# A change to a kernel

A Trainium2 kernel in raw Bass. Each change is traced through the code before it is run; then its result is given, and at the end why.

## The inputs

From the reference program:

~~~python
kernel_name = 'mk_conv_preact_d2_conv_nchw768_32eb48'
~~~

The reference program's inputs, by name, type and shape:

~~~text
x: float32 [2, 768, 64, 64]
L0_conv_in_proj_w: float32 [1536, 768]
L0_conv_conv_w: float32 [1536, 1, 3, 3]
L0_conv_conv_b: float32 [1536]
L0_conv_x_proj_w: float32 [56, 1536]
L0_conv_dt_w: float32 [1, 1536, 48]
L0_conv_dt_b: float32 [1, 1536]
L0_conv_A_log: float32 [1, 1536, 4]
L0_conv_D_param: float32 [1, 1536]
L0_conv_ln_g: float32 [1536]
L0_conv_ln_b: float32 [1536]
L0_conv_out_proj_w: float32 [768, 1536]
L1_conv_W_qkv: float32 [768, 768]
L1_conv_W_out: float32 [768, 768]
L1_conv_temp: float32 [12, 1]
~~~

## The kernel

This version passes the check below. Parts that the changes do not touch are left out, as marked.

~~~python
from contextlib import ExitStack
import concourse.bass as bass
from concourse import mybir
from concourse.alu_op_type import AluOpType as ALU
F32 = mybir.dt.float32
F32R = mybir.dt.float32r
ACT = mybir.ActivationFunctionType
AX = mybir.AxisListType
P = 128
EXPSET = "natural_log_exp_and_others"
SPSET = "softplus"
def wait(eng, sem, value):
    if value > 0:
        eng.wait_ge(sem, value)
# ... lines 15 to 32 left out
def group_norm_scale(vec, pe, act, nc, s, stats, nstat, tmp, psum, quad, eps, scale, bias):
    own, dev, mean_g, var_g = tmp[:, 0:2], tmp[:, 2:3], tmp[:, 3:4], tmp[:, 4:5]
    lg, half = tmp[:, 5:6], tmp[:, 6:7]
    v, p, a = s
    def vector_steps(v0, p0, a0):
        if stats is None:
            nc.vector.tensor_copy(dev, own[:, 0:1]).then_inc(v, 1)
        else:
            nc.vector.bn_aggr(own, stats.rearrange("p n s -> p (n s)")).then_inc(v, 1)
        vec.wait_ge(p, p0 + 1)
        nc.vector.tensor_copy(mean_g, psum[:, 0:1]).then_inc(v, 1)
        vec.wait_ge(v, v0 + 2)
        nc.vector.tensor_sub(dev, own[:, 0:1], mean_g).then_inc(v, 1)
        vec.wait_ge(v, v0 + 3)
        nc.vector.tensor_mul(dev, dev, dev).then_inc(v, 1)
        vec.wait_ge(v, v0 + 4)
        nc.vector.tensor_add(dev, dev, own[:, 1:2]).then_inc(v, 1)
        vec.wait_ge(p, p0 + 2)
        nc.vector.tensor_scalar(var_g, psum[:, 1:2], eps, None, ALU.add).then_inc(v, 1)
        vec.wait_ge(a, a0 + 2)
        nc.vector.tensor_mul(lg, half, half).then_inc(v, 1)
        vec.wait_ge(v, v0 + 7)
        nc.vector.tensor_mul(lg, lg, var_g).then_inc(v, 1)
        vec.wait_ge(v, v0 + 8)
        nc.vector.tensor_scalar(lg, lg, -0.5, 1.5, ALU.mult, ALU.add).then_inc(v, 1)
        vec.wait_ge(v, v0 + 9)
        nc.vector.tensor_mul(scale, lg, half).then_inc(v, 1)
        vec.wait_ge(v, v0 + 10)
        nc.vector.tensor_scalar(bias, mean_g, scale, -1.0, ALU.mult, ALU.mult).then_inc(v, 1)
    def tensor_steps(v0, p0, a0):
        pe.wait_ge(v, v0 + 1)
        nc.tensor.matmul(psum[:, 0:1], quad, own[:, 0:1], start=True, stop=True).then_inc(p, 1)
        pe.wait_ge(v, v0 + 5)
        nc.tensor.matmul(psum[:, 1:2], quad, dev, start=True, stop=True).then_inc(p, 1)
    def scalar_steps(v0, p0, a0):
        act.wait_ge(v, v0 + 6)
        nc.scalar.activation(lg, var_g, ACT.Ln).then_inc(a, 1)
        act.wait_ge(a, a0 + 1)
        nc.scalar.activation(half, lg, ACT.Exp, scale=-0.5).then_inc(a, 1)
    return vector_steps, tensor_steps, scalar_steps
GN_V, GN_P, GN_A = 11, 2, 2
def build(nc, x, win, wout, xpw, dtw, cw, cols, alog, wqkv, wo2, temp, quad_d, pick_d, sel_d, selb_d,
          ident_d, out):
    B, C, H, W = x.shape
    T = H * W
    ROWS = 8
    N = ROWS * W
    CPB = H // ROWS
    NCH = B * CPB
    XT = C // P
    K = win.shape[0]
    NT = NCH * K
    R = dtw.shape[0]
    NS = 4
    PW = W + 2
    XTR = x.rearrange("b (p t) h w -> b p t (h w)", t=XT)
    OUTR = out.rearrange("b (p t) h w -> b p t (h w)", t=XT)
    x1_d = nc.dram_tensor("x1_scratch", [B, P, XT, T], F32).ap()
    woc_d = nc.dram_tensor("wout_scratch", [XT, P, K, P], F32).ap()
    bc_d = nc.dram_tensor("bc_scratch", [NCH, 2 * NS, N], F32).ap()
    q_d = nc.dram_tensor("q_scratch", [B, XT, CPB, P, N], F32).ap()
    with ExitStack() as keep:
        def sbk(name, shape):
            return keep.enter_context(nc.sbuf_tensor(name, shape, F32))
        quad = sbk("quad", [P, P])
        gsc = sbk("gsc", [P, 2 * B])
        gbi = sbk("gbi", [P, 2 * B])
        stats1 = sbk("stats1", [P, CPB * XT, 6])
        sum1 = sbk("sum1", [P, B, CPB * XT])
        sq1 = sbk("sq1", [P, B, CPB * XT])
        gtmp = sbk("gtmp", [P, 12])
# ... lines 104 to 110 left out
def layer0(nc, g):
    (B, C, T, N, ROWS, W, CPB, NCH, XT, K, NT, R, NS, PW) = (
        g[n] for n in "B C T N ROWS W CPB NCH XT K NT R NS PW".split())
    XTR, x1_d, woc_d, bc_d = g["XTR"], g["x1_d"], g["woc_d"], g["bc_d"]
    quad, gsc, gbi, stats1, gtmp = g["quad"], g["gsc"], g["gbi"], g["stats1"], g["gtmp"]
    sum1, sq1 = g["sum1"], g["sq1"]
    DI = K * P
    with ExitStack() as ctx:
        def sb(name, shape):
            return ctx.enter_context(nc.sbuf_tensor(name, shape, F32))
        cwt = sb("conv_w", [P, K, 9])
        colt = sb("cols", [P, 5, K])
        At = sb("A", [P, K * NS])
        xpt = sb("xproj_w", [P, K, 64])
        dtt = sb("dt_w", [64 + R, DI // 2])
        bm = sb("b_m", [P, XT])
        pick = sb("pick", [P, 2])
        ident0 = sb("ident0", [P, P])
        rst = sb("token_rstd", [P, N // P])
        tst = sb("token_stats", [P, 4, N // P])
# ... lines 131 to 241 stand in the diff
        WV = sb("win_v", [P, NW * XT * P + NV * (ROWS + 2) * PW])
        WR = WV[:, 0:NW * XT * P].rearrange("p (s t q) -> p s t q", s=NW, t=XT)
        OR = sb("wout_ring", [P, NO, HALF, P])
# ... lines 245 to 252 stand in the diff
        DL = sb("delta", [P, ND, N])
        DU = sb("du", [P, N])
        SQ = sb("sq", [P, 2, N])
        LS = sb("ln_sums", [P, N])
        CT = sb("conv_part", [P, 2, N])
        RS = sb("ln_rstd", [P, N])
        XD = sb("x_dbl", [P, N])
        JK = ctx.enter_context(nc.sbuf_tensor("sq_out", [P, N], mybir.dt.bfloat16))
        ST = sb("state", [P, K, NS])
        def ps(name, shape):
            return ctx.enter_context(nc.psum_tensor(name, shape, F32))
        p_in, p_cv, p_ln, p_op = (ps("p_" + n, [P, N]) for n in "in cv ln op".split())
        p_dt, p_da = ps("p_dt", [P, 2, N]), ps("p_da", [P, 2, N])
        p_sq, p_y = (p_ln[0:32, :], p_ln[32:64, :]), (p_ln[64:96, :], p_ln[96:P, :])
        def sem(name):
            return ctx.enter_context(nc.semaphore(name))
        s_win = [sem(f"s_win{n}") for n in range(NW)]
        s_wor = [sem(f"s_wor{n}") for n in range(NO)]
        s_xin, s_bw, s_b, s_c = sem("s_xin"), sem("s_bw"), sem("s_b"), [sem("s_c0"), sem("s_c1")]
        s_gv, s_gp, s_ga, s_st = sem("s_gv1"), sem("s_gp1"), sem("s_ga1"), sem("s_st1")
        s_xs = [sem(f"s_xst{n}") for n in range(4)]
        s_xrl = [sem(f"s_xrl{n}") for n in range(NX)]
        s_xrs = [sem(f"s_xrs{n}") for n in range(NX)]
# ... lines 276 to 284 stand in the diff
        NSP = 4
        S_XP, S_LN, S_OP = (12, 13, 14), 31, 31
        S_OV = S_OP + 2
        CL = NCH - 1
# ... lines 289 to 294 stand in the diff
            i = S - lag
            return i if 0 <= i < NT else None
# ... lines 297 to 307 left out
        def half_at(S):
            c, e = divmod(S - S_OP, K)
# ... lines 310 to 312 left out
            return r if not odd and 0 <= r < XT * CL else None
        NPIECE = CPB * XT
# ... lines 315 to 327 stand in the diff
            k = c % CPB
            lo = 0 if c == 0 else (ROWS * k + 1) * W
            hi = T if k == CPB - 1 else (ROWS * (k + 1) + 1) * W
            return lo, hi
        def joint(c):
            return c % CPB == CPB - 1 and c < CL
        def joints(c):
            return max(c, 0) // CPB if not joint(c) else c // CPB + 1
# ... lines 336 to 351 left out
        def rows(ap):
            return ap.rearrange("p (r w) -> p r w", w=W)
        def load_x(eng, c):
            lo, hi = cols_of(c)
            wait(eng, s_inp, K * c)
            eng.dma_start(XN[:, :, 0:hi - lo], XTR[c // CPB, :, :, lo:hi]).then_inc(s_xin, 16)
            if joint(c):
                eng.dma_start(XN[:, :, N - W:N], XTR[c // CPB + 1, :, :, 0:W]).then_inc(s_xin, 16)
        with nc.Block() as block:
            @block.sync
            def _(sp):
                def load_win(i):
                    if i < NT:
                        wait(sp, s_inp, i - NW + 1)
                        sp.dma_start(WR[:, i % NW], g["win"][i % K]).then_inc(s_win[i % NW], 16)
                def load_wout(e):
                    if e < 2 * XT * CL + 4:
                        wait(sp, s_op, e - NO + 1)
                        m, h = divmod(e % (2 * XT), 2)
                        if e >= 2 * XT * CL:
# ... lines 372 to 388 stand in the diff
                    r = out_at(S, S_OV - 1)
                    if r is not None:
                        c, m = divmod(r, XT)
                        b, k = divmod(c, CPB)
                        if r >= NX:
                            sp.wait_ge(s_xrs[r % NX], 16 * (r // NX))
                            sp.wait_ge(s_bn, r - NX + 1)
                        sp.dma_start(XR[:, r % NX, :], XTR[b, :, m, k * N:(k + 1) * N])\
                          .then_inc(s_xrl[r % NX], 16)
                    r = out_at(S, S_OV + 2)
                    if r is not None:
                        c, m = divmod(r, XT)
                        b, k = divmod(c, CPB)
# ... lines 402 to 408 stand in the diff
                        sp.wait_ge(s_xd, c + 1)
                        sp.dma_start(bc_d[c], XD[R:R + 2 * NS, :]).then_inc(s_bw, 16)
                        sp.wait_ge(s_bw, 16 * (c + 1))
                        wait(sp, s_dbu, K * c)
                        sp.dma_start(BB[:].rearrange("p n t -> p (n t)"),
                                     bc_d[c, 0:NS].rearrange("n t -> (n t)").partition_broadcast(P))\
# ... lines 415 to 422 left out
                    if S == NT + 2:
# ... lines 424 to 426 left out
                        for m in range(4):
                            dst = WOA[:, m] if m < 2 else WOB[:, m - 2]
                            sp.dma_start(dst, woc_d[m]).then_inc(s_wol, 16)
                    if S == S_PAIR:
                        sp.wait_ge(s_op, 2 * XT * (CL - 1))
                        for m in range(XT):
                            sp.dma_start(last_x(m), XTR[B - 1, :, m, T - N:T]).then_inc(s_xll, 16)
                for e in range(SLOTS - S_OP + 1, 2 * XT * CL + 4):
                    load_wout(e)
                for r in range(XT * CL, XT * NCH):
                    sp.wait_ge(s_ov, r + 1)
# ... lines 438 to 444 stand in the diff
                    pe.wait_ge(s_xd, i // K + 1)
                    wait(pe, s_delta, i)
                    wait(pe, s_rstd, norms_before(S))
                    for h in range(2):
                        jj = (i % K) // 2
                        nc.tensor.matmul(p_dt[:, h, :], dtt[64 * h:64 * h + R, jj * P:(jj + 1) * P],
# ... lines 451 to 481 stand in the diff
                    pe.wait_ge(s_xe, c + 1)
                    nc.tensor.matmul(p_dt[:, 1, :], fold[:], XD[:], start=True, stop=True).then_inc(s_xf, 1)
                def out_proj(c, m, ks):
# ... lines 485 to 487 left out
                    if ks[0] == 0:
                        wait(pe, s_ov, r)
                    pe.wait_ge(s_wor[e % NO], 16 * (e // NO + 1))
                    for k in ks:
                        last = nc.tensor.matmul(p_op[:], OR[:, e % NO, k - h * HALF, :], ucol(c * K + k),
                                                start=(k == 0), stop=(k == K - 1))
                    if ks[-1] % HALF == HALF - 1:
# ... lines 495 to 501 stand in the diff
                            pe.wait_ge(s_tap, len(TAPS) * NT)
                        else:
                            pe.wait_ge(s_delta, NT)
                            pe.wait_ge(s_rstd, CL)
                    pe.wait_ge(s_y, K * CL + ks[-1] + 1)
                    for k in ks:
                        for m in ms:
                            w = WOA[:, m] if m < 2 else WOB[:, m - 2]
                            last = nc.tensor.matmul(last_bank(m), w[:, k, :], ucol(K * CL + k),
                                                    start=(k == 0), stop=(k == K - 1))
                            if k == K - 1:
                                last.then_inc(s_opl, 1)
                def last_out_proj(m):
                    for h in range(2):
                        e = 2 * XT * CL + 2 * (m - 4) + h
                        pe.wait_ge(s_wor[e % NO], 16 * (e // NO + 1))
                        for k in range(h * HALF, (h + 1) * HALF):
# ... lines 519 to 533 stand in the diff
                    within = new is not None and new >= K
                    inside = new is not None and to_fold is not None
# ... lines 536 to 589 left out
                    for q in range(3):
# ... lines 591 to 596 left out
                        for k in range(4 * q, 4 * q + 4):
                            h = k % 2
                            last = nc.tensor.matmul(p_dt[64 * h:64 * h + 64, 0, :], xpt[:, k, :], ucol(c * K + k),
# ... lines 600 to 608 left out
                pe.wait_ge(s_ov, XT * CL)
                last_out_proj(4)
                last_out_proj(5)
# ... lines 612 to 624 stand in the diff
                        nc.scalar.activation(o, o, ACT.Identity, bias=gbi[:, b + 1:b + 2], scale=gsc[:, b + 1:b + 2])\
                          .then_inc(s_xn, 1)
                def decay(i, n):
                    j = i % K
                    act.wait_ge(s_delta, i + 1)
                    wait(act, s_cm, NS * i + n - 1)
                    nc.scalar.activation(p_da[:, n % 2, :], DL[:, i % ND, :], ACT.Exp,
                                         scale=At[:, j * NS + n:j * NS + n + 1]).then_inc(s_da, 1)
                def keep_state(i, p):
                    act.wait_ge(s_cm, NS * i + 2 * p + 2)
                    nc.scalar.activation(ST[:, i % K, 2 * p:2 * p + 2], p_da[:, :, N - 1], ACT.Copy).then_inc(s_scp, 1)
                def product(i, n):
                    wait(act, s_conv, 2 * (i - 1) + n + 1)
                    nc.scalar.activation(rows(CT[:, n]), win_view(i, 2, 1 + n), ACT.Copy,
                                         scale=cwt[:, i % K, 7 + n:8 + n]).then_inc(s_ct, 1)
                def row_out(i):
# ... lines 641 to 647 stand in the diff
                        act.wait_ge(s_du, i - ND + 1)
                        act.wait_ge(s_da, NS * (i - ND + 1))
                    nc.scalar.activation(DL[:, i % ND, :], p_dt[:, i % 2, :], ACT.Softplus,
                                         bias=dtb[:, i % K:i % K + 1]).then_inc(s_delta, 1)
                def evacuate(i):
                    c, j = divmod(i, K)
                    k = c % CPB
                    wait(act, s_tap, len(TAPS) * (i - NV + 1))
                    wait(act, s_ct, 2 * (i - NV + 1))
                    if c > 0 and k == 0:
                        act.wait_ge(s_hout, houts(i - K))
                        nc.scalar.activation(VS[:, i % NV, 1, 1:1 + W], HA[:, j, 1], ACT.Copy).then_inc(s_hin, 1)
                    if k > 0:
                        act.wait_ge(s_hout, houts(i - K))
                        nc.scalar.activation(VS[:, i % NV, 0:2, 1:1 + W], HA[:, j], ACT.Copy)\
# ... lines 663 to 705 stand in the diff
                        norm1_shift()
                    if S == S_NORM1 + 4:
                        norm1_scale()
                    c = chunk_at(S, S_LN + 2)
                    if c is not None:
                        act.wait_ge(s_rsb, c + 1)
                        wait(act, s_oa, XT * c)
                        nc.scalar.activation(RS[:], norm_bank(c)[:, 1, :], ACT.Copy).then_inc(s_rstd, 1)
# ... lines 714 to 751 left out
                    if c is not None:
                        act.wait_ge(s_xf, c + 1)
                        nc.scalar.activation(XD[:], p_dt[:, 1, :], ACT.Copy).then_inc(s_xd, 1)
                    if S % K == 0 and S < NT:
                        load_norm(S // K)
                    c = chunk_at(S, S_LN + 1)
# ... lines 758 to 764 stand in the diff
                        nc.scalar.preload_act_table_set(SPSET)
                        softplus(pairs[0])
                        softplus(pairs[0] + 1)
                        nc.scalar.preload_act_table_set(EXPSET)
# ... lines 769 to 819 left out
                for r in range(XT * CL, XT * NCH):
                    act.wait_ge(s_ov, r + 1)
                    wait(act, s_bn, r)
                    n = (r % XT) * CPB + CPB - 1
                    nc.scalar.activation(JK[:], last_x(r % XT), ACT.Square, bias=gbi[:, B - 1:B],
# ... lines 825 to 832 stand in the diff
                        gi = G[:, y % NG]
                        pool.wait_ge(s_cm, NS * (y + 1))
                        nc.gpsimd.dma_start(gi[:, 0:2], gi[:, 2:4], accum_op=ALU.add).then_inc(s_ns1[y % NG], 16)
                    b = tile(S, L_CONV + 1)
                    if b is not None:
                        pool.wait_ge(s_ct, 2 * b + 1)
                        pool.wait_ge(s_tap, len(TAPS) * (b + 1))
                        nc.gpsimd.tensor_tensor(ucol(b), ucol(b), CT[:, 0], ALU.add).then_inc(s_conv, 1)
                        pool.wait_ge(s_ct, 2 * b + 2)
                        pool.wait_ge(s_conv, 2 * b + 1)
                        nc.gpsimd.tensor_tensor(ucol(b), ucol(b), CT[:, 1], ALU.add).then_inc(s_conv, 1)
                    if i is not None:
                        pool.wait_ge(s_delta, i + 1)
                        wait(pool, s_dbu, i)
                        nc.gpsimd.tensor_tensor(DU[:], DL[:, i % ND, :], ucol(i), ALU.mult).then_inc(s_du, 1)
                    if i is not None:
                        c = i // K
                        pool.wait_ge(s_du, i + 1)
                        wait(pool, s_y, i - NG + 1)
                        pool.wait_ge(s_b, 16 * (c + 1))
                        nc.gpsimd.tensor_tensor(G[:, i % NG], DU[:].unsqueeze(1).broadcast_to([P, NS, N]),
                                                BB[:], ALU.mult).then_inc(s_dbu, 1)
                    if y is not None:
                        pool.wait_ge(s_ns1[y % NG], 16 * (y // NG + 1))
                        nc.gpsimd.tensor_tensor(gi[:, 0], gi[:, 0], gi[:, 1], ALU.add).then_inc(s_ns2, 1)
                    if y is not None:
                        pool.wait_ge(s_ns2, y + 1)
                        pool.wait_ge(s_skip, y + 1)
                        nc.gpsimd.tensor_tensor(ucol(y), ucol(y), gi[:, 0], ALU.add).then_inc(s_y, 1)
                    i = tile(S, 0)
                    if i is not None:
                        k, j = (i // K) % CPB, i % K
                        if j < NV and k in (0, CPB - 1):
                            wait(pool, s_tap, len(TAPS) * (i - NV + 1))
                            wait(pool, s_ct, 2 * (i - NV + 1))
                            nc.gpsimd.memset(VS[:, i % NV, 0 if k == 0 else ROWS + 1, :], 0.0).then_inc(s_zero, 1)
            @block.vector
            def _(vec):
# ... lines 871 to 881 left out
                def times_c(i, n):
                    vec.wait_ge(s_scan, NS * i + n + 1)
                    vec.wait_ge(s_c[n // 2], 16 * (i // K + 1))
                    nc.vector.tensor_tensor(G[:, i % NG, n], p_da[:, n % 2, :], CB[:, n], ALU.mult).then_inc(s_cm, 1)
                def tap(i, q):
# ... lines 887 to 891 left out
                        vec.wait_ge(s_tap, len(TAPS) * i + q)
# ... lines 893 to 898 stand in the diff
                    nc.vector.scalar_tensor_tensor(rows(dst), win_view(i, dy, dx),
                                                   cwt[:, j, 3 * dy + dx:3 * dy + dx + 1],
                                                   rows(p_cv[:]), ALU.mult, ALU.add).then_inc(s_tap, 1)
                def scale_out(r):
                    vec.wait_ge(s_op, 2 * r + 2)
                    vec.wait_ge(s_rstd, r // XT + 1)
                    nc.vector.tensor_tensor(p_op[:], p_op[:], RS[:], ALU.mult).then_inc(s_oa, 1)
                def residual_add(r):
                    m = r % XT
                    vec.wait_ge(s_oa, r + 1)
                    vec.wait_ge(s_xrl[r % NX], 16 * (r // NX + 1))
                    bb, k = divmod(r // XT, CPB)
# ... lines 911 to 924 stand in the diff
                        scan(a, 1)
# ... lines 926 to 951 left out
                    if c is not None:
# ... lines 953 to 957 left out
                        nc.vector.tensor_scalar(tst[:, 3, :], tcol(c, 5), -0.5, 1.5, ALU.mult, ALU.add)\
                          .then_inc(s_nt, 1)
                        vec.wait_ge(s_nt, 4 * c + 3)
                        nc.vector.tensor_tensor(rst[:], tcol(c, 4), tst[:, 3, :], ALU.mult).then_inc(s_nt, 1)
                    if b is not None:
                        for n in range(3, len(TAPS)):
                            tap(b, n)
# ... lines 965 to 971 stand in the diff
                    nc.vector.tensor_tensor(last_bank(m), last_bank(m), RS[:], ALU.mult).then_inc(s_oa, 1)
                def add_last(r):
# ... lines 974 to 980 stand in the diff
                    scale_last(r)
                    add_last(r)
def layer1(nc, g):
    (B, C, T, N, CPB, XT) = (g[n] for n in "B C T N CPB XT".split())
    x1_d, q_d, OUTR = g["x1_d"], g["q_d"], g["OUTR"]
    quad, gsc, gbi, gtmp = g["quad"], g["gsc"], g["gbi"], g["gtmp"]
    sum1, sq1 = g["sum1"], g["sq1"]
    NH = 12
# ... lines 989 to 992 left out
    with ExitStack() as ctx:
        def sb(name, shape, dtype=F32):
            return ctx.enter_context(nc.sbuf_tensor(name, shape, dtype))
        WX = sb("w_split", [P, XT, XT, 2, P], F32R)
# ... lines 997 to 1000 left out
        RX = sb("x1_ring", [P, NRX, N])
        LT = sb("logits_t", [P, N])
# ... lines 1003 to 1017 left out
        WR = RX[:].rearrange("p s n -> p (s n)")[:, 0:2 * C].rearrange("p (s q o) -> p s q o", s=2, q=XT)
# ... lines 1019 to 1022 left out
        def sem(name):
            return ctx.enter_context(nc.semaphore(name))
# ... lines 1025 to 1654 left out
def kernel(**inputs):
# ... lines 1656 to 1659 left out
    C, DI = 768, 1536
    XT, K = C // P, DI // P
    NH = a["l1_temp"].shape[0]
# ... lines 1663 to 1665 left out
    pick = np.zeros((P, 2, P), np.float32)
# ... lines 1667 to 1694 left out
~~~

## The check

Each version is built for the chip and then run in the instruction-level simulator with its race detector on. The run must end, and the outputs must be finite and agree with the reference within bounds. A version can fail by a data race, a semaphore race, a deadlock, NaN or inf, wrong values, a read of memory that it has not written, or a refusal by the build. The simulator fills memory that was never written with NaN and refuses most reads of bytes that still belong to an earlier tile.

## Change 1, to the kernel above

~~~diff
--- before.py
+++ after.py
@@ -131,111 +131,8 @@
         fold = sb("fold", [P, P])
         ones32 = sb("ones32", [P, 32])
         convb, dtb, Dp, lng, lnb = (colt[:, n, :] for n in range(5))
-        with ExitStack() as c0:
-            NXR = 4
-            xs = c0.enter_context(nc.sbuf_tensor("xstage", [P, NXR, T], F32))
-            stats0 = c0.enter_context(nc.sbuf_tensor("stats0", [P, CPB * XT, 6], F32))
-            wst = c0.enter_context(nc.sbuf_tensor("wstage", [P, K, C], F32))
-            wsg = c0.enter_context(nc.sbuf_tensor("wscaled", [P, K, C], F32))
-            avg = c0.enter_context(nc.sbuf_tensor("avg", [P, P], F32))
-            swap = c0.enter_context(nc.sbuf_tensor("swap", [P, P], F32))
-            pm = c0.enter_context(nc.psum_tensor("pm", [P, 2, 512], F32))
-            pb = c0.enter_context(nc.psum_tensor("pb", [P, 512], F32))
-            pg = c0.enter_context(nc.psum_tensor("pg", [P, 512], F32))
-            s_par = c0.enter_context(nc.semaphore("s_par"))
-            s_wst = c0.enter_context(nc.semaphore("s_wst"))
-            s_xs = [c0.enter_context(nc.semaphore(f"s_xs{n}")) for n in range(NXR)]
-            s_st = c0.enter_context(nc.semaphore("s_st"))
-            s_gv = c0.enter_context(nc.semaphore("s_gv"))
-            s_gp = c0.enter_context(nc.semaphore("s_gp"))
-            s_ga = c0.enter_context(nc.semaphore("s_ga"))
-            s_set = c0.enter_context(nc.semaphore("s_set"))
-            s_wsg = c0.enter_context(nc.semaphore("s_wsg"))
-            s_cm = c0.enter_context(nc.semaphore("s_colmean"))
-            s_bmp = c0.enter_context(nc.semaphore("s_bmp"))
-            s_cen = c0.enter_context(nc.semaphore("s_cen"))
-            s_wod = c0.enter_context(nc.semaphore("s_wod"))
-            s_A = c0.enter_context(nc.semaphore("s_A"))
-            H2 = C // 2
-            dtw2 = g["dtw"].rearrange("r (j two p) -> two r j p", two=2, p=P)
-            params = [(cwt[:], g["cw"]), (colt[:], g["cols"]), (At[:], g["alog"]),
-                      (dtt[0:R, :].rearrange("r (j p) -> r j p", p=P), dtw2[0]),
-                      (dtt[64:64 + R, :].rearrange("r (j p) -> r j p", p=P), dtw2[1]),
-                      (quad[:], g["quad_d"]), (fold[:], g["ident_d"]), (ident0[:], g["ident_d"]),
-                      (swap[0:64, :], g["ident_d"][64:P, :]), (swap[64:P, :], g["ident_d"][0:64, :])]
-            NB = T // 512
-            with nc.Block() as block:
-                @block.sync
-                def _(sp):
-                    for dst, src in params:
-                        sp.dma_start(dst, src).then_inc(s_par, 16)
-                    sp.wait_ge(s_set, 4)
-                    sp.dma_start(xpt[:, :, 0:R + 2 * NS], g["xpw"]).then_inc(s_par, 16)
-                    sp.dma_start(wst[:], g["wout"]).then_inc(s_wst, 16)
-                    for t in range(XT):
-                        wait(sp, s_st, NB * (t - NXR + 1))
-                        sp.dma_start(xs[:, t % NXR, :], XTR[0, :, t, :]).then_inc(s_xs[t % NXR], 16)
-                    sp.wait_ge(s_cen, 2 * K)
-                    for m in range(XT):
-                        sp.dma_start(woc_d[m], wsg[:, :, m * P:(m + 1) * P]).then_inc(s_wod, 16)
-                    sp.wait_ge(s_wod, 16 * XT)
-                norm_vector, norm_tensor, norm_scalar = group_norm_scale(
-                    nc.vector, nc.tensor, nc.scalar, nc, (s_gv, s_gp, s_ga), stats0, NB * XT, gtmp, pg, quad[:],
-                    1e-5, gsc[:, 0:1], gbi[:, 0:1])
-                @block.vector
-                def _(vec):
-                    nc.vector.memset(avg[:], 1.0 / DI).then_inc(s_set, 1)
-                    nc.vector.memset(ones32[:], 1.0).then_inc(s_set, 1)
-                    nc.vector.memset(pick[0:64, 0:1], 0.0)
-                    nc.vector.memset(pick[0:64, 1:2], 1.0 / (32 * DI))
-                    nc.vector.memset(pick[64:P, 0:1], 1.0 / (32 * DI))
-                    nc.vector.memset(pick[64:P, 1:2], 0.0).then_inc(s_set, 1)
-                    nc.vector.memset(xpt[:], 0.0).then_inc(s_set, 1)
-                    for t in range(XT):
-                        if t == XT - 2:
-                            vec.wait_ge(s_cm, 2)
-                            vec.wait_ge(s_wsg, K)
-                            for k in range(K):
-                                for h in range(2):
-                                    o = wsg[:, k, h * H2:(h + 1) * H2]
-                                    nc.vector.tensor_sub(o, o, pm[:, h, 0:H2]).then_inc(s_cen, 1)
-                        vec.wait_ge(s_xs[t % NXR], 16 * (t // NXR + 1))
-                        for q in range(NB):
-                            nc.vector.bn_stats(stats0[:, t * NB + q, :],
-                                               xs[:, t % NXR, q * 512:(q + 1) * 512]).then_inc(s_st, 1)
-                    vec.wait_ge(s_par, 16 * (len(params) + 1))
-                    nc.vector.tensor_add(fold[:], fold[:], swap[:]).then_inc(s_set, 1)
-                    vec.wait_ge(s_st, NB * XT)
-                    norm_vector(0, 0, 0)
-                    vec.wait_ge(s_bmp, 1)
-                    nc.vector.tensor_copy(bm[:], pb[:, 0:XT]).then_inc(s_set, 1)
-                @block.scalar
-                def _(act):
-                    nc.scalar.preload_act_table_set(EXPSET)
-                    act.wait_ge(s_par, 16 * (len(params) + 1))
-                    nc.scalar.activation(At[:], At[:], ACT.Exp).then_inc(s_A, 1)
-                    act.wait_ge(s_A, 1)
-                    nc.scalar.mul(At[:], At[:], -1.0).then_inc(s_A, 1)
-                    act.wait_ge(s_wst, 16)
-                    for k in range(K):
-                        nc.scalar.activation(wsg[:, k, :], wst[:, k, :], ACT.Copy,
-                                             scale=lng[:, k:k + 1]).then_inc(s_wsg, 1)
-                    norm_scalar(0, 0, 0)
-                @block.tensor
-                def _(pe):
-                    pe.wait_ge(s_set, 1)
-                    pe.wait_ge(s_wsg, K)
-                    for h in range(2):
-                        for k in range(K):
-                            last = nc.tensor.matmul(pm[:, h, 0:H2], avg[:], wsg[:, k, h * H2:(h + 1) * H2],
-                                                    start=(k == 0), stop=(k == K - 1))
-                        last.then_inc(s_cm, 1)
-                    for m in range(XT):
-                        for k in range(K):
-                            last = nc.tensor.matmul(pb[:, m:m + 1], wst[:, k, m * P:(m + 1) * P],
-                                                    lnb[:, k:k + 1], start=(k == 0), stop=(k == K - 1))
-                    last.then_inc(s_bmp, 1)
-                    norm_tensor(0, 0, 0)
+        H2 = C // 2
+        NB = T // 512
         NW, NO, NV, NX, NG, ND = 2, 2, 3, 2, 3, 5
         NU = 3 * K + 4
         HALF = K // 2
@@ -245,8 +142,8 @@
         VS = WV[:, NW * XT * P:].rearrange("p (s r w) -> p s r w", s=NV, r=ROWS + 2)
         HA = sb("halo", [P, K, 2, W])
         UY = sb("uy", [P, NU, N])
-        BB = sb("B_bc", [P, NS, N])
-        CB = sb("C_bc", [P, NS, N])
+        BC = sb("bc", [P, 2 * NS, N])
+        BB, CB = BC[:, 0:NS, :], BC[:, NS:2 * NS, :]
         XN = sb("xn", [P, XT, N + W])
         XR = sb("x_res", [P, NX, N])
         G = sb("g_ring", [P, NG, NS, N])
@@ -276,9 +173,9 @@
         (s_xn, s_inp, s_row, s_rowev, s_vev, s_hin, s_hout, s_tap0, s_tap, s_silu, s_xp, s_xd, s_dt,
          s_delta, s_du, s_dbu, s_da, s_scan, s_scp, s_cm, s_skip,
          s_ns2, s_y, s_sq, s_ln, s_ls, s_rsb, s_e2, s_var, s_vare, s_lv, s_rs0, s_nt,
-         s_rstd, s_op, s_ov, s_bn, s_pad, s_zero, s_oa, s_xe, s_xf, s_ct, s_conv) = (sem("q_" + n) for n in (
+         s_rstd, s_op, s_ov, s_bn, s_zero, s_oa, s_xe, s_xf, s_ct, s_conv) = (sem("q_" + n) for n in (
              "xn inp row rowev vev hin hout tap0 tap silu xp xd dt delta du dbu da "
-             "scan scp cm skip ns2 y sq ln ls rsb e2 var vare lv rs0 nt rstd op ov bn pad "
+             "scan scp cm skip ns2 y sq ln ls rsb e2 var vare lv rs0 nt rstd op ov bn "
              "zero oa xe xf ct conv").split())
         s_ns1 = [sem(f"q_ns1_{n}") for n in range(NG)]
         L_CONV, S_SP, L_CH, L_SCAN, L_Y, L_SQ = 2, 15, 16, 17, 18, 19
@@ -289,6 +186,23 @@
         S_PAIR = K * CL + L_SQ
         SLOTS = K * CL + S_LN + 3
         s_wol, s_opl, s_xll, s_xsl = sem("q_wol"), sem("q_opl"), sem("q_xll"), sem("q_xsl")
+        s_set = sem("q_set")
+        WT = UY[:, 18:36, :].rearrange("p c n -> p (c n)").rearrange("p (k m) -> p k m", k=K)
+        WSTORE = woc_d.rearrange("m p k q -> p k m q")
+        XRAW = G[:].rearrange("p g s n -> p (g s) n")
+        swap, lngd = XD[:, 0:P], XD[:, P:P + K]
+        dtw2 = g["dtw"].rearrange("r (j two p) -> two r j p", two=2, p=P)
+        params = [(At[:], g["alog"]), (cwt[:], g["cw"]), (quad[:], g["quad_d"]), (fold[:], g["ident_d"]), (ident0[:], g["ident_d"]),
+                  (swap[0:64, :], g["ident_d"][64:P, :]), (swap[64:P, :], g["ident_d"][0:64, :]),
+                  (dtt[0:R, :].rearrange("r (j p) -> r j p", p=P), dtw2[0]),
+                  (dtt[64:64 + R, :].rearrange("r (j p) -> r j p", p=P), dtw2[1])]
+        PAR = 16 * (len(params) + 1)
+        WIN = 32
+        WST = WIN + 16 * K
+        SET_X, SET_C, SET_L, SET_F, SET_B = 1, 6, 7, 8, 9
+        S_CEN = 3
+        BM, PM = 1, 3
+        NX0 = XT - 1
         WOA = XN[:].rearrange("p t n -> p (t n)")[:, 0:2 * K * P].rearrange("p (m k q) -> p m k q", m=2, k=K)
         WOB = WV[:, 0:2 * K * P].rearrange("p (m k q) -> p m k q", m=2, k=K)
         def tile(S, lag):
@@ -315,13 +229,24 @@
         S_NORM1 = NPIECE // 2 + 1
         def stage(n):
             return UY[:, NU - 4 + n % 4, :]
+        def stage0(t):
+            return (UY[:, 0:8, :], UY[:, 8:16, :], XRAW[:, 0:8, :], BC[:])[t % 4]
+        def xs_count(n):
+            return n // 4 + 1 + (2 if n % 4 < XT - 4 else 1)
+        def bank_in(i):
+            return p_op if i < 2 * K and i % 2 else p_in
+        def same_bank(i):
+            return i - 2 if i <= 2 * K else i - 1
+        norm0_vector, norm0_tensor, norm0_scalar = group_norm_scale(
+            nc.vector, nc.tensor, nc.scalar, nc, (s_gv, s_gp, s_ga), stats1[:], CPB * XT, gtmp, p_op, quad[:],
+            1e-5, gsc[:, 0:1], gbi[:, 0:1])
         def houts(i):
             return max(min(i + 1, NT - K), 0)
         def hins(i):
             return max(i + 1 - K, 0)
         def zeros(i):
             b, r = divmod(i, CPB * K)
-            return 2 * NV * b + min(r + 1, NV) + min(max(r + 1 - (CPB - 1) * K, 0), NV)
+            return 1 + 2 * NV * b + min(r + 1, NV) + min(max(r + 1 - (CPB - 1) * K, 0), NV)
         def first_rows(i):
             return min(i + 1, K)
         def cols_of(c):
@@ -372,17 +297,35 @@
                             m += XT - 2
                         sp.dma_start(OR[:, e % NO], woc_d[m, :, h * HALF:(h + 1) * HALF, :])\
                           .then_inc(s_wor[e % NO], 16)
+                sp.dma_start(colt[:], g["cols"]).then_inc(s_wol, 16)
+                sp.dma_start(WT, g["wout"]).then_inc(s_wol, 16)
+                sp.dma_start(stage0(0).rearrange("p c n -> p (c n)"), XTR[0, :, 0, :]).then_inc(s_xs[0], 16)
+                for dst, src in params:
+                    sp.dma_start(dst, src).then_inc(s_xll, 16)
+                sp.wait_ge(s_set, SET_X)
+                sp.dma_start(xpt[:, :, 0:R + 2 * NS], g["xpw"]).then_inc(s_xll, 16)
+                for t in range(1, XT):
+                    wait(sp, s_st, NB * (t - 3))
+                    sp.dma_start(stage0(t).rearrange("p c n -> p (c n)"), XTR[0, :, t, :]).then_inc(s_xs[t % 4], 16)
+                load_x(sp, 0)
                 for i in range(NW - 1):
                     load_win(i)
-                load_wout(0)
+                lo, hi = cols_of(1)
+                sp.wait_ge(s_st, 3 * NB)
+                sp.dma_start(XRAW[:, 0:XT, 0:hi - lo], XTR[0, :, :, lo:hi]).then_inc(s_xsl, 16)
                 for S in range(SLOTS):
-                    if S == 0:
-                        load_x(sp, 0)
                     load_win(S + NW - 1)
+                    if 0 <= S - S_CEN - 1 < K:
+                        k = S - S_CEN - 1
+                        sp.wait_ge(s_set, SET_B + 2 * (k + 1))
+                        sp.dma_start(WSTORE[:, k], WT[:, k, :].rearrange("p (m q) -> p m q", q=P)).then_inc(s_wol, 16)
+                    if S == S_OP - 1:
+                        sp.wait_ge(s_wol, WST)
+                        load_wout(0)
                     for n in (2 * S, 2 * S + 1):
                         if n < NPIECE:
                             t, k = divmod(n, CPB)
-                            wait(sp, s_st, n - 3)
+                            sp.wait_ge(s_st, NPIECE + max(n - 3, 0))
                             sp.dma_start(stage(n), XTR[1, :, t, k * N:(k + 1) * N]).then_inc(s_xs[n % 4], 16)
                     if S >= S_OP:
                         load_wout(S - S_OP + 1)
@@ -402,7 +345,7 @@
                         sp.wait_ge(s_ov, r + 1)
                         sp.dma_start(x1_d[b, :, m, k * N:(k + 1) * N], XR[:, r % NX, :])\
                           .then_inc(s_xrs[r % NX], 16)
-                    if S % K == K - 1 and S < NT - 1:
+                    if S % K == K - 1 and K <= S < NT - 1:
                         load_x(sp, (S + 1) // K)
                     c = chunk_at(S, S_XP[2] + 1)
                     if c is not None:
@@ -438,7 +381,7 @@
                     sp.dma_start(x1_d[B - 1, :, r % XT, T - N:T], last_x(r % XT)).then_inc(s_xsl, 16)
                 for n in range(NX):
                     sp.wait_ge(s_xrs[n], 16 * ((XT * CL - n + NX - 1) // NX))
-                sp.wait_ge(s_xsl, 16 * XT)
+                sp.wait_ge(s_xsl, 16 + 16 * XT)
             @block.tensor
             def _(pe):
                 def delta_pair(i, S):
@@ -451,31 +394,28 @@
                                          XD[64 * h:64 * h + R, :], start=True, stop=True).then_inc(s_dt, 1)
                 def first_row(i):
                     pe.wait_ge(s_win[i % NW], 16 * (i // NW + 1))
-                    pe.wait_ge(s_xn, 1)
-                    wait(pe, s_vev, i)
-                    wait(pe, s_hout, houts(i - 1))
+                    wait(pe, s_rowev, i)
                     for t in range(XT):
-                        last = nc.tensor.matmul(p_in[:, 0:W], WR[:, i % NW, t, :], XN[:, t, 0:W],
+                        if i == 0:
+                            pe.wait_ge(s_xn, t + 1)
+                        last = nc.tensor.matmul(p_ln[:, 0:W], WR[:, i % NW, t, :], XN[:, t, 0:W],
                                                 start=(t == 0), stop=(t == XT - 1))
                     last.then_inc(s_row, 1)
                 def in_proj(i, fold_of, pair_of, S):
                     c, j = divmod(i, K)
                     lo, hi = cols_of(c)
                     pe.wait_ge(s_win[i % NW], 16 * (i // NW + 1))
-                    pe.wait_ge(s_xn, c + 1 + joints(c))
-                    wait(pe, s_vev, i)
-                    wait(pe, s_hout, houts(i - 1))
-                    off = 0
-                    if c == 0:
-                        off = W
-                        pe.wait_ge(s_rowev, first_rows(i))
+                    pe.wait_ge(s_xn, NX0 + c + 1 + joints(c))
+                    wait(pe, s_vev, same_bank(i) + 1)
+                    wait(pe, s_hout, houts(same_bank(i)))
+                    off = W if c == 0 else 0
                     n = N if joint(c) else hi - lo - off
                     for t in range(XT):
                         if t == 1 and fold_of is not None:
                             fold_xproj(fold_of)
                         if t == 3 and pair_of is not None:
                             delta_pair(pair_of, S)
-                        last = nc.tensor.matmul(p_in[:, 0:n], WR[:, i % NW, t, :], XN[:, t, off:off + n],
+                        last = nc.tensor.matmul(bank_in(i)[:, 0:n], WR[:, i % NW, t, :], XN[:, t, off:off + n],
                                                 start=(t == 0), stop=(t == XT - 1))
                     last.then_inc(s_inp, 1)
                 def fold_xproj(c):
@@ -495,7 +435,7 @@
                         last.then_inc(s_op, 1)
                 def last_products(ms, ks):
                     if ks[0] == 0:
-                        pe.wait_ge(s_wol, 16 * 4)
+                        pe.wait_ge(s_wol, WST + 16 * 4)
                         if ms[0] == 0:
                             pe.wait_ge(s_vev, NT)
                             pe.wait_ge(s_hout, houts(NT - 1))
@@ -519,15 +459,30 @@
                             last = nc.tensor.matmul(last_bank(m), OR[:, e % NO, k - h * HALF, :], ucol(K * CL + k),
                                                     start=(k == 0), stop=(k == K - 1))
                         last.then_inc(s_op, 1)
+                pe.wait_ge(s_wol, WIN)
+                for m in range(XT):
+                    for k in range(K):
+                        last = nc.tensor.matmul(p_dt[:, 1, m:m + 1], WT[:, k, m * P:(m + 1) * P], lnb[:, k:k + 1],
+                                                start=(k == 0), stop=(k == K - 1))
+                last.then_inc(s_opl, 1)
+                pe.wait_ge(s_set, SET_L)
+                for h in range(2):
+                    for k in range(K):
+                        last = nc.tensor.matmul(p_da[:, h, 0:H2], lngd[:, k:k + 1].broadcast_to([P, P]),
+                                                WT[:, k, h * H2:(h + 1) * H2], start=(k == 0), stop=(k == K - 1))
+                    last.then_inc(s_opl, 1)
+                pe.wait_ge(s_xll, PAR)
+                norm0_tensor(0, 0, 0)
+                pe.wait_ge(s_set, SET_F)
                 for S in range(SLOTS):
                     if S == S_NORM1 + 1:
-                        pe.wait_ge(s_gv, 1)
+                        pe.wait_ge(s_gv, GN_V + 1)
                         nc.tensor.matmul(p_op[:, 0:1], quad[:], gtmp[:, 0:1], start=True, stop=True).then_inc(s_gp, 1)
                     if S == S_NORM1 + 3:
-                        pe.wait_ge(s_ga, 4)
+                        pe.wait_ge(s_ga, GN_A + 4)
                         nc.tensor.matmul(p_op[:, 1:2], quad[:], gtmp[:, 2:3], start=True, stop=True).then_inc(s_gp, 1)
                     if S == S_OP:
-                        pe.wait_ge(s_ga, 13)
+                        pe.wait_ge(s_ga, GN_A + 13)
                     pairs = pairs_at(S)
                     new = tile(S, 0)
                     to_fold = chunk_at(S, S_XP[2] + 1)
@@ -612,13 +567,31 @@
             @block.scalar
             def _(act):
                 nc.scalar.preload_act_table_set(EXPSET)
-                act.wait_ge(s_pad, 1)
+                act.wait_ge(s_zero, 1)
+                act.wait_ge(s_wol, WIN)
+                act.wait_ge(s_xll, PAR)
+                nc.scalar.activation(At[:], At[:], ACT.Exp).then_inc(s_lv, 1)
+                act.wait_ge(s_lv, 1)
+                nc.scalar.mul(At[:], At[:], -1.0).then_inc(s_lv, 1)
+                act.wait_ge(s_lv, 2)
+                norm0_scalar(0, 0, 0)
+                act.wait_ge(s_gv, GN_V)
                 def load_norm(c):
                     lo, hi = cols_of(c)
-                    act.wait_ge(s_xin, 16 * (c + 1 + joints(c)))
                     b = c // CPB
                     o = XN[:, :, 0:hi - lo]
-                    nc.scalar.activation(o, o, ACT.Identity, bias=gbi[:, b:b + 1], scale=gsc[:, b:b + 1])\
+                    if c == 0:
+                        act.wait_ge(s_xin, 16)
+                        for t in range(XT):
+                            nc.scalar.activation(o[:, t], o[:, t], ACT.Identity, bias=gbi[:, 0:1], scale=gsc[:, 0:1])\
+                              .then_inc(s_xn, 1)
+                        return
+                    if c == 1:
+                        act.wait_ge(s_xsl, 16)
+                        act.wait_ge(s_inp, K)
+                    else:
+                        act.wait_ge(s_xin, 16 * (c + joints(c)))
+                    nc.scalar.activation(o, XRAW[:, 0:XT, 0:hi - lo] if c == 1 else o, ACT.Identity, bias=gbi[:, b:b + 1], scale=gsc[:, b:b + 1])\
                       .then_inc(s_xn, 1)
                     if joint(c):
                         o = XN[:, :, N - W:N]
@@ -641,7 +614,7 @@
                     wait(act, s_tap, len(TAPS) * (i - NV + 1))
                     wait(act, s_ct, 2 * (i - NV + 1))
                     act.wait_ge(s_row, first_rows(i))
-                    nc.scalar.activation(VS[:, i % NV, 1, 1:1 + W], p_in[:, 0:W], ACT.Copy).then_inc(s_rowev, 1)
+                    nc.scalar.activation(VS[:, i % NV, 1, 1:1 + W], p_ln[:, 0:W], ACT.Copy).then_inc(s_rowev, 1)
                 def softplus(i):
                     act.wait_ge(s_dt, i + 1)
                     if i >= ND:
@@ -663,43 +636,43 @@
                           .then_inc(s_hin, 1)
                     act.wait_ge(s_inp, i + 1)
                     nr = ROWS - 1 if k == CPB - 1 else ROWS
-                    nc.scalar.activation(VS[:, i % NV, 2:2 + nr, 1:1 + W], rows(p_in[:, 0:nr * W]), ACT.Copy)\
+                    nc.scalar.activation(VS[:, i % NV, 2:2 + nr, 1:1 + W], rows(bank_in(i)[:, 0:nr * W]), ACT.Copy)\
                       .then_inc(s_vev, 1)
                     if k < CPB - 1:
                         wait(act, s_hin, hins(i))
-                        nc.scalar.activation(HA[:, j], rows(p_in[:, N - 2 * W:N]), ACT.Copy).then_inc(s_hout, 1)
+                        nc.scalar.activation(HA[:, j], rows(bank_in(i)[:, N - 2 * W:N]), ACT.Copy).then_inc(s_hout, 1)
                     elif c < CL:
                         wait(act, s_hin, hins(i))
-                        nc.scalar.activation(HA[:, j, 1], p_in[:, N - W:N], ACT.Copy).then_inc(s_hout, 1)
+                        nc.scalar.activation(HA[:, j, 1], bank_in(i)[:, N - W:N], ACT.Copy).then_inc(s_hout, 1)
                 def norm1_shift():
                     own_m, own_v, dev, mean = gtmp[:, 0:1], gtmp[:, 1:2], gtmp[:, 2:3], gtmp[:, 3:4]
-                    act.wait_ge(s_gp, 1)
+                    act.wait_ge(s_gp, GN_P + 1)
                     nc.scalar.activation(mean, p_op[:, 0:1], ACT.Copy).then_inc(s_ga, 1)
                     nc.scalar.activation(dev, p_op[:, 0:1], ACT.Identity, bias=own_m, scale=-1.0).then_inc(s_ga, 1)
-                    act.wait_ge(s_ga, 2)
+                    act.wait_ge(s_ga, GN_A + 2)
                     nc.scalar.activation(gtmp[:, 7:8], dev, ACT.Square).then_inc(s_ga, 1)
-                    act.wait_ge(s_ga, 3)
+                    act.wait_ge(s_ga, GN_A + 3)
                     nc.scalar.activation(dev, gtmp[:, 7:8], ACT.Identity, bias=own_v).then_inc(s_ga, 1)
                 def norm1_scale():
                     mean, var, lg, half, t = (gtmp[:, n:n + 1] for n in range(3, 8))
                     scale, bias = gsc[:, 1:2], gbi[:, 1:2]
-                    act.wait_ge(s_gp, 2)
+                    act.wait_ge(s_gp, GN_P + 2)
                     nc.scalar.activation(var, p_op[:, 1:2], ACT.Copy, bias=1e-5).then_inc(s_ga, 1)
-                    act.wait_ge(s_ga, 5)
+                    act.wait_ge(s_ga, GN_A + 5)
                     nc.scalar.activation(lg, var, ACT.Ln).then_inc(s_ga, 1)
-                    act.wait_ge(s_ga, 6)
+                    act.wait_ge(s_ga, GN_A + 6)
                     nc.scalar.activation(half, lg, ACT.Exp, scale=-0.5).then_inc(s_ga, 1)
-                    act.wait_ge(s_ga, 7)
+                    act.wait_ge(s_ga, GN_A + 7)
                     nc.scalar.activation(t, half, ACT.Square).then_inc(s_ga, 1)
-                    act.wait_ge(s_ga, 8)
+                    act.wait_ge(s_ga, GN_A + 8)
                     nc.scalar.activation(lg, t, ACT.Copy, scale=var).then_inc(s_ga, 1)
-                    act.wait_ge(s_ga, 9)
+                    act.wait_ge(s_ga, GN_A + 9)
                     nc.scalar.activation(t, lg, ACT.Copy, bias=1.5, scale=-0.5).then_inc(s_ga, 1)
-                    act.wait_ge(s_ga, 10)
+                    act.wait_ge(s_ga, GN_A + 10)
                     nc.scalar.activation(scale, t, ACT.Copy, scale=half).then_inc(s_ga, 1)
-                    act.wait_ge(s_ga, 11)
+                    act.wait_ge(s_ga, GN_A + 11)
                     nc.scalar.activation(t, mean, ACT.Copy, scale=scale).then_inc(s_ga, 1)
-                    act.wait_ge(s_ga, 12)
+                    act.wait_ge(s_ga, GN_A + 12)
                     nc.scalar.activation(bias, t, ACT.Copy, scale=-1.0).then_inc(s_ga, 1)
                 for S in range(SLOTS):
                     if S == S_NORM1 + 2:
@@ -758,7 +731,7 @@
                     if c is not None:
                         act.wait_ge(s_vare, c + 1)
                         nc.scalar.activation(tcol(c, 4), tst[:, 2, :], ACT.Ln).then_inc(s_lv, 1)
-                        act.wait_ge(s_lv, c + 1)
+                        act.wait_ge(s_lv, c + 3)
                         nc.scalar.activation(tcol(c, 4), tcol(c, 4), ACT.Exp, scale=-0.5).then_inc(s_rs0, 1)
                     pairs = pairs_at(S)
                     if len(pairs) == 1 and S % 4 == 1:
@@ -825,8 +798,8 @@
                                          scale=gsc[:, B - 1:B], accum_out=sq1[:, B - 1, n:n + 1]).then_inc(s_bn, 1)
             @block.gpsimd
             def _(pool):
-                nc.gpsimd.memset(VS, 0.0).then_inc(s_pad, 1)
-                pool.wait_ge(s_pad, 1)
+                nc.gpsimd.memset(VS, 0.0).then_inc(s_zero, 1)
+                pool.wait_ge(s_zero, 1)
                 for S in range(SLOTS):
                     y, i = tile(S, L_Y), tile(S, L_CH)
                     if y is not None:
@@ -893,6 +866,8 @@
                     dst = p_cv[:]
                     if q == len(TAPS) - 1:
                         dst = ucol(i)
+                        if i == 18:
+                            vec.wait_ge(s_wol, WST)
                         if i >= NU:
                             cf, jf = divmod(i - NU, K)
                             vec.wait_ge(s_op, 2 * XT * cf + 2 * XT - (1 if jf < HALF else 0))
@@ -911,14 +886,40 @@
                     nc.vector.scalar_tensor_tensor(XR[:, r % NX, :], p_op[:], bm[:, m:m + 1], XR[:, r % NX, :],
                                                    ALU.add, ALU.add,
                                                    accum_out=sum1[:, bb, m * CPB + k:m * CPB + k + 1]).then_inc(s_ov, 1)
+                nc.vector.memset(xpt[:], 0.0).then_inc(s_set, 1)
+                nc.vector.memset(ones32[:], 1.0).then_inc(s_set, 1)
+                nc.vector.memset(pick[0:64, 0:1], 0.0).then_inc(s_set, 1)
+                nc.vector.memset(pick[0:64, 1:2], 1.0 / (32 * DI)).then_inc(s_set, 1)
+                nc.vector.memset(pick[64:P, 0:1], 1.0 / (32 * DI)).then_inc(s_set, 1)
+                nc.vector.memset(pick[64:P, 1:2], 0.0).then_inc(s_set, 1)
+                vec.wait_ge(s_wol, WIN)
+                nc.vector.tensor_scalar(lngd, lng, 1.0 / DI, None, ALU.mult).then_inc(s_set, 1)
+                for t in range(XT):
+                    vec.wait_ge(s_xs[t % 4], 16 * (t // 4 + 1))
+                    for q in range(NB):
+                        nc.vector.bn_stats(stats1[:, t * NB + q, :], stage0(t)[:, q, :]).then_inc(s_st, 1)
+                    if t == XT - 2:
+                        vec.wait_ge(s_xll, PAR)
+                        nc.vector.tensor_add(fold[:], fold[:], swap).then_inc(s_set, 1)
+                        vec.wait_ge(s_opl, BM)
+                        nc.vector.tensor_copy(bm[:], p_dt[:, 1, 0:XT]).then_inc(s_set, 1)
+                vec.wait_ge(s_st, NPIECE)
+                norm0_vector(0, 0, 0)
                 for S in range(SLOTS):
                     for n in (2 * S - 2, 2 * S - 1):
                         if 0 <= n < NPIECE:
-                            vec.wait_ge(s_xs[n % 4], 16 * (n // 4 + 1))
+                            vec.wait_ge(s_xs[n % 4], 16 * xs_count(n))
                             nc.vector.bn_stats(stats1[:, n, :], stage(n)).then_inc(s_st, 1)
                     if S == S_NORM1:
-                        vec.wait_ge(s_st, NPIECE)
+                        vec.wait_ge(s_st, 2 * NPIECE)
                         nc.vector.bn_aggr(gtmp[:, 0:2], stats1[:].rearrange("p n s -> p (n s)")).then_inc(s_gv, 1)
+                    if 0 <= S - S_CEN < K:
+                        k = S - S_CEN
+                        vec.wait_ge(s_opl, PM)
+                        for h in range(2):
+                            o = WT[:, k, h * H2:(h + 1) * H2]
+                            nc.vector.scalar_tensor_tensor(o, o, lng[:, k:k + 1], p_da[:, h, 0:H2],
+                                                           ALU.mult, ALU.subtract).then_inc(s_set, 1)
                     a, b, r = tile(S, L_SCAN), tile(S, L_CONV), out_at(S, S_OV)
                     if a is not None:
                         scan(a, 0)
@@ -965,7 +966,7 @@
                 def scale_last(r):
                     m = r % XT
                     if m < 4:
-                        vec.wait_ge(s_opl, 2 * (m // 2) + m % 2 + 1)
+                        vec.wait_ge(s_opl, PM + 2 * (m // 2) + m % 2 + 1)
                     else:
                         vec.wait_ge(s_op, 2 * XT * CL + 2 * (m - 4) + 2)
                     vec.wait_ge(s_rstd, NCH)
@@ -974,7 +975,7 @@
                     m = r % XT
                     n = m * CPB + CPB - 1
                     vec.wait_ge(s_oa, r + 1)
-                    vec.wait_ge(s_xll, 16 * XT)
+                    vec.wait_ge(s_xll, PAR + 16 * XT)
                     nc.vector.scalar_tensor_tensor(last_x(m), last_bank(m), bm[:, m:m + 1], last_x(m), ALU.add, ALU.add,
                                                    accum_out=sum1[:, B - 1, n:n + 1]).then_inc(s_ov, 1)
                 for r in range(XT * CL, XT * NCH):
~~~

### Trace

1. Hunks in order.
 - The setup block is removed, with its stage, weight, avg and swap buffers, its PSUM pm/pb/pg, its semaphores and its closing barrier.
 - `BB`, `CB` become slices of `BC`.
 - `s_pad` goes; `s_set` comes.
 - New views: `WT` (UY 18:36), `XRAW` (G), `swap`/`lngd` (XD).
 - New helpers `stage0`, `xs_count`, `bank_in`, `same_bank`; `zeros` gains 1.
 - Sync loads everything in the main block, stores woc_d per k, delays `load_wout(0)` and skips `load_x(1)`.
 - TensorE: first row moves to p_ln, in_proj alternates p_in/p_op, setup matmuls go to p_dt, p_da and p_op.
 - ScalarE: A, norm0, split `load_norm`, offsets on s_ga, s_gp, s_lv.
 - GpSimd: the memset counts on s_zero.
 - VectorE: memsets, statistics, centring, a wait at i == 18, offsets on s_opl, s_xll, s_st.

2. Shapes. `stage0` needs 8 columns of N to equal T, and `stage0(t)[:, q, :]` pairs with 512-wide statistics, so N=512, CPB=8, NB=8, NPIECE=48, T=4096, XT=6, K=12, NU=40. WT is 18·512 = 9216 = 12·768. BC is 8·512, G 12·512. No new allocation is large: BC replaces two tensors of the same total, and the old stage was already freed.

3. Statistics staging. Does a load overwrite a stage still being read? t=4 reuses UY 0:8 after `wait(sp, s_st, NB * (t - 3))` = 8; t=5 waits 16. XRAW takes chunk 1 after `s_st` 24, when t=2 is done. s_xs[0] and [1] receive two loads each, [2] and [3] one; `xs_count(0)` = 0+1+2 = 3 and `xs_count(2)` = 2 match. Piece n=0 goes out at `s_st` 48. Each semaphore has one load in flight. Closed.

4. Counts of s_set: xpt 1, ones32 2, pick 3 to 6, lngd 7, fold 8, bm 9, then two per k. SET_X, SET_L, SET_F, SET_B agree, and the sync wait `SET_B + 2 * (k + 1)` runs 11 to 33. s_wol: colt and WT give 32, 12 stores give 224 = WST, four loads follow to 288, which `WST + 16 * 4` equals. Stores start only after VectorE passed WIN, so WIN cannot be met by them. s_xll: 9 params and xpw give 160 = PAR, then 96.

5. Weights. Row sums use `lngd[:, k:k+1].broadcast_to([P, P])`, so every output row is the sum of lng·W/DI; the update `o*lng - p_da` is the old centring. The bm matmuls read raw WT: VectorE edits only after `s_opl` 3, and bm is increment 1. The store rearranges woc_d to p, k, m, q and matches WT's (m q). `load_wout(0)` at S=30 waits 224 first, so DRAM is ordered. The scalar_tensor_tensor form has one PSUM input, which the Trainium skill's PSUM page allows for VectorE. The matmul output is 384 fp32 columns, within a bank. The repeated stationary column is a zero free-axis step; the Trainium skill does not say more on that.

6. UY reuse. ucol(0..15) are written from S=2 by VectorE, after its own 48 statistics. ucol(18) is written at S=20 after `vec.wait_ge(s_wol, WST)`; later ones follow on the same engine, and GpSimd adds only after s_tap. Slots 36 to 39 stay with `stage`.

7. XD reuse. swap is read for fold before SET_F, and TensorE waits SET_F before the loop; lngd is read by TensorE before the loop. XD is first written for x_proj after TensorE's later matmuls. Closed.

8. PSUM p_op. norm0 uses columns 0:2. in_proj(1) writes p_op; it needs `s_xn` 6, which ScalarE gives after `act.wait_ge(s_gv, GN_V)`, past VectorE's reads. Odd i below 24 use p_op, all else p_in. in_proj(2) waits s_vev 1 (tile 0, p_in), in_proj(3) waits 2 (tile 1, p_op), in_proj(24) waits 23 (tile 22), in_proj(25) waits 25 (tile 24). The norm1 matmul at S=26 follows in_proj(25), whose s_vev 25 and s_hout 25 cover tile 23. Closed.

9. PSUM p_ln. first_row(i) waits `s_rowev` i, so row i-1 has been copied. Do the norm sums hit it early? L_SQ is 19, and by then TensorE has waited s_vev 18, after all twelve row copies on ScalarE. Closed.

10. PSUM p_da. VectorE reads it for centring at S=3 to 14. ScalarE's decay(0) overwrites it after `s_delta` 1. That needs XD of chunk 0, which takes ucol 0..11, the last tapped at VectorE slot 13: not enough for the k=11 read at slot 14. What else orders it? evacuate(15) waits s_tap for tile 12, tapped at slot 14 after the centring lines. The exact place of evacuate and decay in the ScalarE slot is left out; with L_CH 16 against tile lag 0, evacuate(15) should come before the decay of tile 0.

11. Chunk 1. `load_x` skips S=11; XRAW was loaded early and load_norm(1) waits `s_xsl` 16 and `s_inp` 12, so TensorE has finished with XN. G's first writer at S=16 waits s_delta, issued after load_norm(1) on FIFO ScalarE, and TensorE's in_proj(12) waited s_xn 7. For c=2, s_xin 32 is two loads; c=7 asks 128 = seven loads and one joint. BC is overwritten only after s_xd 1, long after t=3.

12. Normalisation offsets. GN_V+1, GN_P+1, +2, GN_A+4 and +13 follow norm0's 11, 2, 2 increments; the thirteen ScalarE steps of norm1 count to 15. s_lv gains 2 for A, and the wait is c+3. s_zero starts at 1 and `zeros` adds 1. Rewriting stats1 follows the waited bn_aggr.

13. Deadlock. Sync at S=4 waits VectorE slot 3, which needs tile 0 and pieces 4, 5, loaded at S=2. At S=15 it waits slot 14, needing pieces 26, 27 (sync S=13) and win tiles already issued. VectorE at S=20 needs the S=15 store, which sync issues before that slot's x_dbl waits. VectorE at t=4 needs only TensorE's first group. No cycle.

14. Parameters. ScalarE waits WIN, PAR and its own s_lv; VectorE waits both; TensorE waits SET_F, PAR and WIN; GpSimd reads none of them. Every moved read has a wait.

15. Forecast: a pass. The riskiest new access is the centring read of p_da against the first decay, closed by evacuate's `wait(act, s_tap, len(TAPS) * (i - NV + 1))`. Left-out placement is the remaining doubt.

Verdict before the run: it passes the check (chance of passing: 82 in 100).

### Result

The version passed the check.

## Why change 1 passed

A near version failed with a semaphore race:

~~~text
SemaphoreRace: DVE (I-20283) waits for semaphore $113 s_xst0 >= 32, which can be met by SP (I-70) (incremented it to 32) and also by SP (I-78) (incremented it to 48): on hardware the wait may pass after either.
~~~

From that version to this one:

~~~diff
--- before.py
+++ after.py
@@ -326,6 +326,5 @@
                         if n < NPIECE:
                             t, k = divmod(n, CPB)
-                            if n > 3:
-                                sp.wait_ge(s_st, NPIECE + n - 3)
+                            sp.wait_ge(s_st, NPIECE + max(n - 3, 0))
                             sp.dma_start(stage(n), XTR[1, :, t, k * N:(k + 1) * N]).then_inc(s_xs[n % 4], 16)
                     if S >= S_OP:
~~~

It holds because the change reuses `s_xs` for two loading sequences, and one wait separates them. On `s_xs[0]`, the loads for t=0, t=4 and piece 0 raise the count to 16, 32 and 48. VectorE waits for 32 at t=4, using `16 * (t // 4 + 1)`.

`sp.wait_ge(s_st, NPIECE + max(n - 3, 0))` holds pieces 0 to 3 until `s_st` is 48. All 48 `bn_stats` of the six tiles are then done, so VectorE has already passed the wait for 32.

In the near version `if n > 3:` skipped that wait for pieces 0 to 3. The last `s_st` value SP had waited for was 24, which covers t=0 to 2 only. The message names both increments that could meet the wait, to 32 and to 48. I-70 is likely the t=4 load and I-78 likely piece 0.

The rule behind the message: an increment that a wait did not count must be ordered after the wait, or after the increments that the wait counted. The Trainium skill's DMA page gives the chip reason: engines finish independently, so two DMAs in flight on one semaphore can fill its count before the first has landed. The near version on a chip: not run.

Later pieces follow the same pattern: piece 4 waits for 49, after piece 0 has been read.

The trace in hindsight. The forecast was right. Step 3 decided it: "Piece n=0 goes out at `s_st` 48" is the ordering the near version lacked, and its counts of 3 and 2 from `xs_count` recount correctly.



Step 4 names only VectorE as past WIN before the stores. TensorE is also past it through `s_opl` 3, and ScalarE through norm0. Step 15 ranked p_da riskiest, while the near run broke at the shared staging semaphore.

Step 10 rested on the left-out placement of evacuate and decay, and step 9 on left-out norm-sum lines. The pass settles both for the checker. It also settles, for build and simulator, step 5's doubt about the repeated stationary column.

To carry over. When a prologue's loads and a later loop's loads count on the same DMA semaphores, check that each load of the loop's first trips is issued only after the consumer has passed its last prologue wait on that semaphore, or after the loads which that wait counts have completed.
